# Attention pass: rotary, value and output splits moved off GpSimd to ScalarE and VectorE, with a new order of transposes, PV products and q/k turns in each step

A Trainium2 kernel in raw Bass, reviewed for correctness before it was run.

## The reference

~~~python
import numpy as np
import jax
import jax.numpy as jnp
def _softmax(x, axis=-1):
    return jax.nn.softmax(x, axis=axis)
def _gelu(x):
    return jax.nn.gelu(x, approximate=True)
def _silu(x):
    return jax.nn.silu(x)
def _sigmoid(x):
    return jax.nn.sigmoid(x)
def _layernorm(x, axis=-1, eps=1e-05):
    m = jnp.mean(x, axis=axis, keepdims=True)
    v = jnp.var(x, axis=axis, keepdims=True)
    return (x - m) / jnp.sqrt(v + eps)
def _scatter_add(tgt, idx, src, axis=0):
    return tgt.at[idx].add(src)
def _segment_sum(src, seg, n):
    return jax.ops.segment_sum(src, seg, n)
kernel_name = 'mk_adaln_d1_jaxref_r2_9c056e'
def setup_inputs(seed: int=0):
    np.random.seed(seed)
    _w = jnp.asarray
    def _L0_attn_setup():
        import jax, jax.numpy as jnp
        import numpy as np
        B, T, DM = (2, 1024, 512)
        DH = 128
        NH = DM // DH
        ROTARY_BASE = 10000.0
        def fractional_rope(x, base):
            dh = x.shape[-1]
            rot, skip = jnp.split(x, 2, axis=-1)
            width = rot.shape[-1]
            half = width // 2
            t = rot.shape[-2]
            positions = jnp.arange(t)[:, None]
            dims = jnp.arange(half)
            ang_freqs = jnp.power(base, -dims / half)[None, :]
            radians = positions * ang_freqs
            cos = jnp.cos(radians).astype(x.dtype)
            sin = jnp.sin(radians).astype(x.dtype)
            even, odd = jnp.split(rot, 2, axis=-1)
            r_even = even * cos - odd * sin
            r_odd = even * sin + odd * cos
            return jnp.concatenate([r_even, r_odd, skip], axis=-1)
        key = jax.random.key(seed)
        ks = jax.random.split(key, 5)
        scale = (1.0 / DM) ** 0.5
        x = jax.random.normal(ks[0], (B, T, DM), dtype=jnp.float32)
        wq = jax.random.normal(ks[1], (NH, DM, DH), dtype=jnp.float32) * scale
        wk = jax.random.normal(ks[2], (NH, DM, DH), dtype=jnp.float32) * scale
        wv = jax.random.normal(ks[3], (NH, DM, DH), dtype=jnp.float32) * scale
        wo = jax.random.normal(ks[4], (NH * DH, DM), dtype=jnp.float32) * (1.0 / (NH * DH)) ** 0.5
        return {'x': x, 'wq': wq, 'wk': wk, 'wv': wv, 'wo': wo}
    _L0_attn_in = _L0_attn_setup()
    def _L0_ffn_setup():
        import jax, jax.numpy as jnp
        import numpy as np
        HIDDEN = 512
        INTER = 2048
        key = jax.random.key(seed)
        k1, k2, k3, k4, k5 = jax.random.split(key, 5)
        hidden_states = jax.random.normal(k1, (4, 1024, HIDDEN), dtype=jnp.float32)
        W1 = jax.random.normal(k2, (HIDDEN, INTER), dtype=jnp.float32) * (1.0 / np.sqrt(HIDDEN))
        b1 = jax.random.normal(k3, (INTER,), dtype=jnp.float32) * 0.02
        W2 = jax.random.normal(k4, (INTER, HIDDEN), dtype=jnp.float32) * (1.0 / np.sqrt(INTER))
        b2 = jax.random.normal(k5, (HIDDEN,), dtype=jnp.float32) * 0.02
        return {'hidden_states': hidden_states, 'W1': W1, 'b1': b1, 'W2': W2, 'b2': b2}
    _L0_ffn_in = _L0_ffn_setup()
    _L0_c = _w((lambda *s: np.random.randn(*s).astype(np.float32) * 0.05)(8, 512))
    _L0_wmod = _w((lambda *s: np.random.randn(*s).astype(np.float32) * 0.05)(512, 6 * 512) * 512 ** (-0.5))
    _d = {'L0_attn_x': _L0_attn_in['x'], 'L0_attn_wq': _L0_attn_in['wq'], 'L0_attn_wk': _L0_attn_in['wk'], 'L0_attn_wv': _L0_attn_in['wv'], 'L0_attn_wo': _L0_attn_in['wo'], 'L0_ffn_W1': _L0_ffn_in['W1'], 'L0_ffn_b1': _L0_ffn_in['b1'], 'L0_ffn_W2': _L0_ffn_in['W2'], 'L0_ffn_b2': _L0_ffn_in['b2'], 'L0_c': _L0_c, 'L0_wmod': _L0_wmod}
    _x0 = _d['L0_attn_x']
    _d['L0_attn_x'] = jax.random.normal(jax.random.fold_in(jax.random.key(seed), 1), (8, 1024, 512), dtype=_x0.dtype)
    del _x0
    return _d
def reference(L0_attn_x, L0_attn_wq, L0_attn_wk, L0_attn_wv, L0_attn_wo, L0_ffn_W1, L0_ffn_b1, L0_ffn_W2, L0_ffn_b2, L0_c, L0_wmod):
    def _L0_attn_ref(x, wq, wk, wv, wo):
        import jax, jax.numpy as jnp
        import numpy as np
        B, T, DM = (2, 1024, 512)
        DH = 128
        NH = DM // DH
        ROTARY_BASE = 10000.0
        def fractional_rope(x, base):
            dh = x.shape[-1]
            rot, skip = jnp.split(x, 2, axis=-1)
            width = rot.shape[-1]
            half = width // 2
            t = rot.shape[-2]
            positions = jnp.arange(t)[:, None]
            dims = jnp.arange(half)
            ang_freqs = jnp.power(base, -dims / half)[None, :]
            radians = positions * ang_freqs
            cos = jnp.cos(radians).astype(x.dtype)
            sin = jnp.sin(radians).astype(x.dtype)
            even, odd = jnp.split(rot, 2, axis=-1)
            r_even = even * cos - odd * sin
            r_odd = even * sin + odd * cos
            return jnp.concatenate([r_even, r_odd, skip], axis=-1)
        b, t, dm = x.shape
        q = jnp.einsum('btd,hdk->bhtk', x, wq)
        k = jnp.einsum('btd,hdk->bhtk', x, wk)
        v = jnp.einsum('btd,hdk->bhtk', x, wv)
        q = fractional_rope(q, ROTARY_BASE)
        k = fractional_rope(k, ROTARY_BASE)
        inv_sqrt_dh = DH ** (-0.5)
        q = q * inv_sqrt_dh
        k = k * inv_sqrt_dh
        s = jnp.einsum('bhik,bhjk->bhij', q, k)
        i = jnp.arange(t)[:, None]
        j = jnp.arange(t)[None, :]
        mask = jnp.less(i, j).astype(s.dtype)
        s = s - 1e+30 * mask
        p = jax.nn.softmax(s, axis=-1)
        o = jnp.einsum('bhij,bhjv->bihv', p, v)
        o = jnp.reshape(o, (b, t, NH * DH))
        return jnp.einsum('bto,od->btd', o, wo)
    def _L0_ffn_ref(hidden_states, W1, b1, W2, b2):
        import jax, jax.numpy as jnp
        import numpy as np
        HIDDEN = 512
        INTER = 2048
        h = jax.nn.relu(jnp.einsum('bsh,hi->bsi', hidden_states, W1) + b1)
        return jnp.einsum('bsi,ih->bsh', h, W2) + b2
    x = L0_attn_x
    mod = (_silu(L0_c) @ L0_wmod).reshape(L0_c.shape[0], 6, 1, -1)
    sa, ca, ga, sb, cb, gb = (mod[:, 0], mod[:, 1], mod[:, 2], mod[:, 3], mod[:, 4], mod[:, 5])
    ga = (2 * (ga >= 0) - 1) * jnp.maximum(jnp.abs(ga), 0.25)
    gb = (2 * (gb >= 0) - 1) * jnp.maximum(jnp.abs(gb), 0.25)
    h = _layernorm(x, axis=-1) * (1 + ca) + sa
    x = x + ga * _L0_attn_ref(h, L0_attn_wq, L0_attn_wk, L0_attn_wv, L0_attn_wo)
    h = _layernorm(x, axis=-1) * (1 + cb) + sb
    x = x + gb * _L0_ffn_ref(h, L0_ffn_W1, L0_ffn_b1, L0_ffn_W2, L0_ffn_b2)
    return x
_drawn_inputs = setup_inputs
def setup_inputs(seed=0):
    import zlib
    import numpy as np
    out = dict(_drawn_inputs(seed))
    spreads = {}
    factors = {'L0_attn_wq': 8.0, 'L0_attn_wk': 8.0, 'L0_ffn_b1': 8.0, 'L0_ffn_b2': 8.0}
    for name, (base, spread) in spreads.items():
        noise = np.random.default_rng([zlib.crc32(name.encode()), seed]).standard_normal(out[name].shape)
        drawn = base * np.exp(spread * noise) if base else spread * noise
        out[name] = jnp.asarray(drawn.astype(out[name].dtype))
    for name, factor in factors.items():
        out[name] = (out[name] * factor).astype(out[name].dtype)
    return out
~~~

## The kernel before

This version passed the check below.

Parts that the change does not touch are left out, as marked.

~~~python
from contextlib import ExitStack
import numpy as np
import concourse.bass as bass
from concourse import mybir
F32 = mybir.dt.float32
F32R = mybir.dt.float32r
BF16 = mybir.dt.bfloat16
ALU = mybir.AluOpType
ACT = mybir.ActivationFunctionType
AX = mybir.AxisListType
P = 128
B, T, D = 8, 1024, 512
H, DH = 4, 128
INTER = 2048
KB = D // P
NT = T // P
IB = INTER // P
ROT = DH // 2
HALF = ROT // 2
QKV = 3 * DH
EPS = 1e-5
GATE_MIN = 0.25
MASKED = -1e30
STEPS = H * NT
CHUNKS = NT + NT // 2
GT = 4
GROUPS = NT // GT
SA, CA, GA, SB, CB, GB, B2G = range(7)
WO_STEP = [2, 3, 4, 6, 7, 8, 10, 11]
LN_STEP = STEPS - NT - 1
TAIL_STEPS = 14
# ... lines 32 to 35 left out
class Step:
# ... lines 37 to 44 left out
    def has_project(self, k):
        return self.kind in ("first", "middle") or (self.kind == "last" and k < STEPS - NT)
    def has_chunk(self, s):
        if s < 0:
            return not (self.kind == "first" and self.h == 0)
        if s < NT:
            return not (self.kind == "first" and self.h == 0)
        return self.kind != "tail"
    def chunk_count(self, s):
        return self.b * (H * CHUNKS) + self.h * CHUNKS + s + 1 - NT
    def chunk(self, s):
        if s < 0:
            return 0, GT - 1, (self.h + 1) % 2
# ... lines 58 to 73 left out
def prepare(nc, t, mod_table, w):
    with ExitStack() as ctx:
        def sb(name, shape, dt=F32):
            return ctx.enter_context(nc.sbuf_tensor(name, shape, dt))
        def sem(name):
            return ctx.enter_context(nc.semaphore(name))
# ... lines 80 to 91 left out
        acc = [ctx.enter_context(nc.psum_tensor(f"mod_acc{r}", [P, D], F32)) for r in range(6)]
# ... lines 93 to 106 left out
        def _(sp):
            for kb in range(KB):
                sp.dma_start(c_cols[:, kb, :], t["c"][:, kb * P:(kb + 1) * P].rearrange("b p -> p b"),
                             allow_slow_non_contiguous=True).then_inc(c_in, 16)
            sp.dma_start(w["cos"][:], t["cos"]).then_inc(const_in, 16)
            sp.dma_start(w["sin"][:], t["sin"]).then_inc(const_in, 16)
            sp.dma_start(w["ident"][:], t["ident"]).then_inc(const_in, 16)
            sp.dma_start(mask[:], t["mask"]).then_inc(const_in, 16)
            sp.dma_start(b2_rows[:], t["b2"].rearrange("(a d) -> a d", a=1).to_broadcast([B, D])).then_inc(const_in, 16)
            for k in range(KB):
                sp.dma_start(wmod[:, k, :], t["wmod"][k * P:(k + 1) * P, :]).then_inc(wmod_in[k], 16)
# ... lines 118 to 121 left out
        def _(act):
            for j in range(4):
                if j >= 2:
                    act.wait_ge(split, 2 * (j - 1))
                for kb in range(KB):
                    if j < 3:
                        src = sources[j][:, kb * P:(kb + 1) * P, :].rearrange("h p k -> p h k")
                        act.dma_start(stage[:, j % 2, kb, :, :], src).then_inc(stage_in[j % 2], 16)
                    else:
                        act.dma_start(stage[:, 1, kb, :, :].rearrange("p h k -> p (h k)"),
# ... lines 132 to 136 left out
        def _(dve):
# ... lines 138 to 165 left out
            link(dve.reciprocal(r_cols[:], d_cols[:]))
            dve.tensor_tensor(silu[:], c_cols[:], r_cols[:], ALU.mult).then_inc(silu_done, 1)
            for j in range(4):
                weights(j)
# ... lines 170 to 174 left out
            for j, r in enumerate((GA, GB)):
# ... lines 176 to 179 left out
                link(dve.scalar_tensor_tensor(out=rows[:, r, :], in0=sign[:, j, :], scalar=-1.0,
                                              in1=mag[:, j, :], op0=ALU.add, op1=ALU.mult))
            dve.tensor_tensor(rows[:, B2G, :], rows[:, GB, :], b2_rows[:], ALU.mult).then_inc(rows_done, 1)
        @block.tensor
        def _(pe):
# ... lines 185 to 191 left out
def attention(nc, t, mod_table, x1, w):
    x_tiles = t["x"].rearrange("b (i p) d -> b i p d", p=P)
    x1_tiles = x1.rearrange("b (i p) d -> b i p d", p=P)
    with ExitStack() as ctx:
        def sb(name, shape, dt=F32):
            return ctx.enter_context(nc.sbuf_tensor(name, shape, dt))
        def psum(name, shape):
            return ctx.enter_context(nc.psum_tensor(name, shape, F32))
        def sem(name):
            return ctx.enter_context(nc.semaphore(name))
# ... lines 202 to 320 left out
        def _(pe):
            def three(out, a_hi, a_lo, b_hi, b_lo, start, stop):
                pe.matmul(out, a_hi, b_hi, start=start, stop=False)
                pe.matmul(out, a_hi, b_lo, start=False, stop=False)
                return pe.matmul(out, a_lo, b_hi, start=False, stop=stop)
            def project(b, h, i, kbs):
                if kbs[0] == 0:
                    pe.wait_ge(hT_lo_done, b * NT + i + 1)
                    if not (isinstance(b, int) and b == 0 and h == 0 and i == 0):
                        pe.wait_ge(nat_copied, b * STEPS + h * NT + i)
                cols = slice(i * P, (i + 1) * P)
                for kb in kbs:
                    ins = three(qkv_ps[:, 0:QKV], hT_hi[:, kb, cols], hT_lo[:, kb, cols],
                                wqkv_hi[:, kb, h, :], wqkv_lo[:, kb, h, :], kb == 0, kb == KB - 1)
                if kbs[-1] == KB - 1:
                    ins.then_inc(qkv_done, 1)
            def turn(n, i):
                pe.wait_ge(rotated, n + 1)
                if not (isinstance(n, int) and n == 0):
                    pe.wait_ge(qk_lo_done, n)
                pe.transpose(turn_ps[:, 0:P], nat[:, i % 2, 0:DH], ident[:])
                pe.transpose(turn_ps[:, P:2 * P], nat[:, i % 2, DH:2 * DH], ident[:]).then_inc(turned, 1)
            def scores(st):
                i, par = st.i, st.h % 2
                pe.wait_ge(qk_lo_done, st.n + 1)
                if not (st.kind == "first" and st.k == 0):
                    pe.wait_ge(exp_done, st.n)
                q_cols = slice(i * P, (i + 1) * P)
                for c in range(0, (i + 1) * P, 512):
                    end = min((i + 1) * P, c + 512)
                    diagonal = end == (i + 1) * P
                    ins = three(s_ps[:, c:end], qT_hi[:, q_cols], qT_lo[:, q_cols],
                                kT_hi[:, par, c:end], kT_lo[:, par, c:end], True, not diagonal)
                    if diagonal:
                        ins = pe.matmul(s_ps[:, i * P:end], w["ident16"][:], w["mask16"][:],
                                        start=False, stop=True)
                ins.then_inc(scores_done, 1)
            def slot(st, s):
                if st.has_chunk(s - 1):
                    group, j, par = st.chunk(s - 1)
                    pe.wait_ge(pT_lo_done, st.chunk_count(s - 1))
                    if j == 0 and not (st.kind == "first" and st.h == 0):
                        before = st.b * (2 * H) + 2 * st.h + (0 if group == 0 else -1)
                        pe.wait_ge(oT_done, before)
                    c0 = max(0, j - GT * group) * P
                    buf = (s - 1) % 2
                    three(o_ps[:, c0:], v_hi[:, par, j, :], v_lo[:, par, j, :],
                          pT_hi[:, buf, c0:], pT_lo[:, buf, c0:], j == 0,
                          j == GT * group + GT - 1).then_inc(pv_done, 1)
                if s < CHUNKS and st.has_chunk(s):
                    group, j, _ = st.chunk(s)
                    last = GT * group + GT - 1
                    head = st.b * STEPS + (st.h - (1 if group == 1 else 0)) * NT
                    pe.wait_ge(probs_done, head + last + 1)
                    count = st.chunk_count(s)
                    if not (st.kind == "first" and st.h == 0 and s < NT + 2):
                        pe.wait_ge(pT_lo_done, count - 2)
                    for i in range(max(j, GT * group), GT * group + GT):
                        c = p_column(i) + j * P
                        o = (i - GT * group) * P
                        ins = pe.transpose(pT_ps[s % 2][:, o:o + P], probs[:, c:c + P], ident[:])
                    ins.then_inc(pT_done, 1)
            def turn_ln(b, i):
                pe.wait_ge(normed, b * NT + i + 1)
                if not (isinstance(b, int) and b == 0 and i == 0):
                    pe.wait_ge(hT_lo_done, b * NT + i)
                if i == 0 and not (isinstance(b, int) and b <= 1):
                    pe.wait_ge(gated_done, (b - 1) * NT)
                for kb in range(KB):
                    ins = pe.transpose(mix_ps[:, kb * P:(kb + 1) * P], x_ln[:, i % 2, kb * P:(kb + 1) * P], ident[:])
                ins.then_inc(ln_turned, 1)
            def output(b, i):
                pe.wait_ge(oT_lo_done, b * NT + i + 1)
                if i == 0:
                    if not (isinstance(b, int) and b == B - 1):
                        pe.wait_ge(hT_lo_done, (b + 2) * NT)
                else:
                    pe.wait_ge(gated_done, b * NT + i)
                for h in range(H):
                    ins = three(mix_ps[:], oT_tile_hi[:, h, :], oT_tile_lo[:, h, :],
                                wo_hi[:, h, :], wo_lo[:, h, :], h == 0, h == H - 1)
                ins.then_inc(y_done, 1)
            for i in range(NT):
                turn_ln(0, i)
                if i > 0:
                    project(0, 0, i - 1, range(KB))
                if i > 1:
                    turn(i - 2, i - 2)
            project(0, 0, NT - 1, range(KB))
            turn(NT - 2, NT - 2)
            def body(b, kind, steps):
                for k in range(steps):
                    st = Step(b, k, kind)
                    i = st.i
                    nb, nh = (b + 1, 0) if st.h == H - 1 else (b, st.h + 1)
                    if kind == "tail" and k >= NT:
                        for j in st.out:
                            output(b - 1, j)
                        continue
                    if st.scores:
                        if st.turn and i == 0:
                            turn(st.n + NT - 1, NT - 1)
                        scores(st)
                    todo = chunks_of(i)
                    slot(st, todo[0])
                    if st.project:
                        project(nb, nh, i, range(0, KB // 2))
                    if st.turn and i > 0:
                        turn(st.n + NT - 1, i - 1)
                    if len(todo) > 1:
                        slot(st, todo[1])
                    if st.project:
                        project(nb, nh, i, range(KB // 2, KB))
                    for j in st.out:
                        output(b - 1, j)
                    t_ln = st.ln(0)
                    if t_ln is not None:
                        turn_ln(b + 1, t_ln)
            batch_rows(pe, body)
        @block.scalar
        def _(act):
            def natural(n, i):
                act.wait_ge(qkv_done, n + 1)
                if not (isinstance(n, int) and n < 2):
                    act.wait_ge(turned, n - 1)
                    act.wait_ge(v_lo_done, n - 1)
                act.activation(nat[:, i % 2, :], qkv_ps[:, 0:QKV], ACT.Copy).then_inc(nat_copied, 1)
            def qk_hi(n, i, par):
                act.wait_ge(turned, n + 1)
                cols = slice(i * P, (i + 1) * P)
                act.activation(qT_hi[:, cols], turn_ps[:, 0:P], ACT.Copy)
                act.activation(kT_hi[:, par, cols], turn_ps[:, P:2 * P], ACT.Copy).then_inc(qk_hi_done, 1)
            def hT_hi_of(b, i):
                act.wait_ge(ln_turned, b * NT + i + 1)
                act.activation(hT_hi[:, :, i * P:(i + 1) * P], mix_ps[:].rearrange("p (k c) -> p k c", k=KB),
                               ACT.Copy).then_inc(hT_hi_done, 1)
            def pT_hi_of(st, s):
                if s < CHUNKS and st.has_chunk(s):
                    group, j, _ = st.chunk(s)
                    c0 = max(0, j - GT * group) * P
                    act.wait_ge(pT_done, st.chunk_count(s))
                    act.activation(pT_hi[:, s % 2, c0:], pT_ps[s % 2][:, c0:], ACT.Copy).then_inc(pT_hi_done, 1)
            def attended(st, s):
                if st.has_chunk(s - 1):
                    group, _, _ = st.chunk(s - 1)
                    act.wait_ge(pv_done, st.chunk_count(s - 1))
                    head = (st.h - 1) % H
                    if head == 0 and not (st.kind == "first"):
                        act.wait_ge(oT_lo_done, (st.b - 1) * NT + (group + 1) * GT)
                    act.activation(oT[:, head, group * GT * P:(group + 1) * GT * P], o_ps[:],
                                   ACT.Copy).then_inc(oT_done, 1)
            def exps(st):
                i = st.i
                W = (i + 1) * P
                act.wait_ge(max_done, st.n + 1)
                act.activation(probs[:, p_column(i):p_column(i) + W], s_ps[:, 0:W], ACT.Exp,
                               bias=neg_max[:, i:i + 1], accum_out=row_sum[:, i:i + 1]).then_inc(exp_done, 1)
            for i in range(NT):
                hT_hi_of(0, i)
                if i > 0:
                    natural(i - 1, i - 1)
                if i > 1:
                    qk_hi(i - 2, i - 2, 0)
            natural(NT - 1, NT - 1)
            qk_hi(NT - 2, NT - 2, 0)
            def body(b, kind, steps):
                for k in range(steps):
                    st = Step(b, k, kind)
                    i = st.i
                    if kind == "tail" and k > NT // 2:
                        continue
                    if st.turn and k > 0:
                        natural(st.n + NT - 1, (i - 1) % NT)
                    if st.turn and i == 0:
                        if k == 0 and kind != "first":
                            natural(st.n + NT - 1, NT - 1)
                        qk_hi(st.n + NT - 1, NT - 1, st.h % 2)
                    todo = chunks_of(i)
                    if i == 0:
                        attended(st, 0)
                    if i == NT // 2:
                        attended(st, NT)
                    if st.scores and len(todo) < 2:
                        exps(st)
                    pT_hi_of(st, todo[0])
                    if st.scores and len(todo) > 1:
                        exps(st)
                    if st.turn and i > 0:
                        qk_hi(st.n + NT - 1, i - 1, (st.h + 1) % 2)
                    if len(todo) > 1:
                        pT_hi_of(st, todo[1])
                    t_ln = st.ln(0)
                    if t_ln is not None:
                        hT_hi_of(b + 1, t_ln)
            batch_rows(act, body)
        @block.vector
        def _(dve):
            def ropes(n, i):
                dve.wait_ge(nat_copied, n + 1)
                if not (isinstance(n, int) and n == 0):
                    dve.wait_ge(rotated, n)
                qk = nat[:, i % 2, 0:2 * DH].rearrange("p (t c) -> p t c", t=2)[:, :, 0:ROT]
                cos = w["cos"][:, i:i + 1, :].to_broadcast([P, 2, ROT])
                sin = w["sin"][:, i:i + 1, :].to_broadcast([P, 2, ROT])
                dve.tensor_tensor(by_cos[:], qk, cos, ALU.mult)
                dve.tensor_tensor(by_sin[:], qk, sin, ALU.mult).then_inc(ropes_done, 1)
            def v_low(n, i, par):
                dve.wait_ge(v_hi_done, n + 1)
                dve.tensor_tensor(v_lo[:, par, i, :], nat[:, i % 2, 2 * DH:QKV], v_hi[:, par, i, :].bitcast(F32),
                                  ALU.subtract).then_inc(v_lo_done, 1)
            def qk_lo(n, i, par):
                dve.wait_ge(qk_hi_done, n + 1)
                cols = slice(i * P, (i + 1) * P)
                dve.tensor_tensor(qT_lo[:, cols], turn_ps[:, 0:P], qT_hi[:, cols].bitcast(F32), ALU.subtract)
                dve.tensor_tensor(kT_lo[:, par, cols], turn_ps[:, P:2 * P], kT_hi[:, par, cols].bitcast(F32),
                                  ALU.subtract).then_inc(qk_lo_done, 1)
            def hT_lo_of(b, i):
                dve.wait_ge(hT_hi_done, b * NT + i + 1)
                dve.tensor_tensor(hT_lo[:, :, i * P:(i + 1) * P], mix_ps[:].rearrange("p (k c) -> p k c", k=KB),
                                  hT_hi[:, :, i * P:(i + 1) * P].bitcast(F32), ALU.subtract).then_inc(hT_lo_done, 1)
            def pT_lo_of(st, s):
                if s < CHUNKS and st.has_chunk(s):
                    group, j, _ = st.chunk(s)
                    c0 = max(0, j - GT * group) * P
                    dve.wait_ge(pT_hi_done, st.chunk_count(s))
                    dve.tensor_tensor(pT_lo[:, s % 2, c0:], pT_ps[s % 2][:, c0:], pT_hi[:, s % 2, c0:].bitcast(F32),
                                      ALU.subtract).then_inc(pT_lo_done, 1)
            def maxima(st):
                i = st.i
                dve.wait_ge(scores_done, st.n + 1)
                dve.tensor_reduce(neg_max[:, i:i + 1], s_ps[:, 0:(i + 1) * P], AX.X, ALU.max,
                                  negate=True).then_inc(max_done, 1)
            def inverse(st):
# ... lines 554 to 560 left out
            def ln_apply(b, i):
# ... lines 562 to 565 left out
                dve.scalar_tensor_tensor(out=x, in0=x, scalar=mean_var[:, i % 2, 0:1], in1=row_ca[:],
                                         op0=ALU.subtract, op1=ALU.mult).then_inc(scaled, 1)
                dve.wait_ge(scaled, b * NT + i + 1)
                dve.wait_ge(rstd_done, b * NT + i + 1)
                dve.scalar_tensor_tensor(out=x, in0=x, scalar=rstd[:, i % 2, :], in1=row_sa[:],
                                         op0=ALU.mult, op1=ALU.add).then_inc(normed, 1)
            def gate(b, i):
                dve.wait_ge(y_done, b * NT + i + 1)
                if i == 0:
                    dve.wait_ge(ga_in, b * 16 + 16)
                if not (isinstance(b, int) and b == 0 and i == 0):
                    dve.wait_ge(x1_done, b * NT + i)
                dve.tensor_tensor(gated[:], mix_ps[:], row_ga[:], ALU.mult).then_inc(gated_done, 1)
            ln_stats(0, 0)
            for i in range(NT):
                ln_apply(0, i)
                if i + 1 < NT:
                    ln_stats(0, i + 1)
                hT_lo_of(0, i)
                if i > 0:
                    ropes(i - 1, i - 1)
                    v_low(i - 1, i - 1, 0)
                if i > 1:
                    qk_lo(i - 2, i - 2, 0)
            ropes(NT - 1, NT - 1)
            v_low(NT - 1, NT - 1, 0)
            qk_lo(NT - 2, NT - 2, 0)
            def body(b, kind, steps):
                for k in range(steps):
                    st = Step(b, k, kind)
                    i = st.i
                    if st.turn and (k > 0 or kind != "first"):
                        n = st.n + NT - 1
                        par = (st.h if i == 0 else st.h + 1) % 2
                        ropes(n, (i - 1) % NT)
                        v_low(n, (i - 1) % NT, par)
                    if st.turn and i == 0:
                        qk_lo(st.n + NT - 1, NT - 1, st.h % 2)
                    if kind != "first":
                        for j in [j for j, s in enumerate(WO_STEP) if s + 1 == k]:
                            gate(b - 1, j)
                    if kind == "tail" and k >= NT:
                        continue
                    todo = chunks_of(i)
                    if st.scores:
                        maxima(st)
                    pT_lo_of(st, todo[0])
                    if st.scores:
                        inverse(st)
                    if st.turn and i > 0:
                        qk_lo(st.n + NT - 1, i - 1, (st.h + 1) % 2)
                    t_ln = st.ln(0)
                    if t_ln is not None:
                        ln_apply(b + 1, t_ln)
                    if len(todo) > 1:
                        pT_lo_of(st, todo[1])
                    if t_ln is not None:
                        hT_lo_of(b + 1, t_ln)
                    t_ln = st.ln(-1)
                    if t_ln is not None:
                        ln_stats(b + 1, t_ln)
            batch_rows(dve, body)
        @block.gpsimd
        def _(pool):
            pool.memset(minus_half[:], -0.5).then_inc(half_set, 1)
            pool.wait_ge(half_set, 1)
            def rotate(n, i):
                pool.wait_ge(ropes_done, n + 1)
                qk = nat[:, i % 2, 0:2 * DH].rearrange("p (t c) -> p t c", t=2)
                even, odd = slice(0, HALF), slice(HALF, ROT)
                pool.tensor_tensor(qk[:, :, even], by_cos[:, :, even], by_sin[:, :, odd], ALU.add)
                pool.tensor_tensor(qk[:, :, odd], by_cos[:, :, odd], by_sin[:, :, even], ALU.add).then_inc(rotated, 1)
            def v_high(n, i, par):
                wait_alone(pool, nat_copied, n + 1, half_set, 1)
                pool.tensor_scalar(v_hi[:, par, i, :], nat[:, i % 2, 2 * DH:QKV], 1.0, None,
                                   ALU.mult).then_inc(v_hi_done, 1)
            def normalise(st):
                i = st.i
                wait_alone(pool, inv_done, st.n + 1, half_set, 1)
                p = probs[:, p_column(i):p_column(i + 1)]
                pool.tensor_scalar(p, p, inv_sum[:, i:i + 1], None, ALU.mult).then_inc(probs_done, 1)
            def inverse_deviation(b, i):
                wait_alone(pool, mv_done, b * NT + i + 1, half_set, 1)
                pool.tensor_scalar(rstd[:, i % 2, :], mean_var[:, i % 2, 1:2], EPS, None, ALU.add).then_inc(eps_done, 1)
                pool.wait_ge(eps_done, b * NT + i + 1)
                pool.tensor_tensor(rstd[:, i % 2, :], rstd[:, i % 2, :], minus_half[:], ALU.pow).then_inc(rstd_done, 1)
            def split_output(b, i):
                group_done = b * (2 * H) + 2 * H - 1 + i // GT
                wait_alone(pool, oT_done, group_done, half_set, 1)
                if not (isinstance(b, int) and b == 0 and i == 0):
                    pool.wait_ge(y_done, b * NT + i)
                src = oT[:, :, i * P:(i + 1) * P]
                pool.tensor_scalar(oT_tile_hi[:], src, 1.0, None, ALU.mult).then_inc(oT_hi_done, 1)
                pool.wait_ge(oT_hi_done, b * NT + i + 1)
                pool.tensor_tensor(oT_tile_lo[:], src, oT_tile_hi[:].bitcast(F32), ALU.subtract).then_inc(oT_lo_done, 1)
            def residual(b, i):
                pool.wait_ge(gated_done, b * NT + i + 1)
                pool.wait_ge(x_res_in[i % 2], b * (NT // 2 * 16) + (i // 2 + 1) * 16)
                x = x_res[:, i % 2, :]
                pool.tensor_tensor(x, x, gated[:], ALU.add).then_inc(x1_done, 1)
            for i in range(NT):
                inverse_deviation(0, i)
                if i > 0:
                    v_high(i - 1, i - 1, 0)
                    rotate(i - 1, i - 1)
            v_high(NT - 1, NT - 1, 0)
            rotate(NT - 1, NT - 1)
            def body(b, kind, steps):
                for k in range(steps):
                    st = Step(b, k, kind)
                    i = st.i
                    if st.turn and (k > 0 or kind != "first"):
                        n = st.n + NT - 1
                        par = (st.h if i == 0 else st.h + 1) % 2
                        v_high(n, (i - 1) % NT, par)
                        rotate(n, (i - 1) % NT)
                    if kind != "first":
                        for j in [j for j, s in enumerate(WO_STEP) if s + 1 == k]:
                            residual(b - 1, j)
                    for j in st.out:
                        split_output(b - 1, j)
                    if st.scores:
                        normalise(st)
                    t_ln = st.ln(-1)
                    if t_ln is not None:
                        inverse_deviation(b + 1, t_ln)
            batch_rows(pool, body)
def ffn(nc, t, mod_table, x1, out):
    x1_groups = x1.rearrange("b (g i p) d -> b g p i d", p=P, i=GT)
    out_groups = out.rearrange("b (g i p) d -> b g p i d", p=P, i=GT)
    N = GT * P
    LN_SLOT = [4, 7, 10, 13]
    with ExitStack() as ctx:
        def sb(name, shape, dt=F32):
            return ctx.enter_context(nc.sbuf_tensor(name, shape, dt))
        def psum(name):
            return ctx.enter_context(nc.psum_tensor(name, [P, 512], F32))
        def sem(name):
            return ctx.enter_context(nc.semaphore(name))
# ... lines 705 to 756 left out
        PIECES = 2 * KB
# ... lines 758 to 770 left out
        def _(sp):
# ... lines 772 to 785 left out
            def store(b, g):
                wait_alone(sp, summed, tiles(b, g) + GT, gb_in, 16)
                sp.dma_start(out_groups[b, g], x[:, g, :, :]).then_inc(out_done[g], 16)
            sp.dma_start(ident[:], t["ident"]).then_inc(const_in, 16)
            sp.dma_start(b1_cols[:], t["b1"].rearrange("(i p) -> p i", p=P),
                         allow_slow_non_contiguous=True).then_inc(const_in, 16)
            for j in range(PIECES):
# ... lines 793 to 797 left out
                else:
                    stage = x[:, j % 2, :, :]
                    src = t["W2"].rearrange("(q i p) d -> q p i d", p=P, i=GT)[j - KB]
                sp.dma_start(stage, src).then_inc(stage_in[j % 2], 16)
            sp.wait_ge(w_made, PIECES)
            load_ln_rows(0)
# ... lines 804 to 822 left out
        def _(pe):
            def three(out_ps, a_hi, a_lo, b_hi, b_lo, start, stop):
                pe.matmul(out_ps, a_hi, b_hi, start=start, stop=False)
                pe.matmul(out_ps, a_hi, b_lo, start=False, stop=False)
                return pe.matmul(out_ps, a_lo, b_hi, start=False, stop=stop)
            def turn(b, g, j):
                n = tiles(b, g) + j
                pe.wait_ge(normed, n + 1)
# ... lines 831 to 875 left out
        def _(act):
            act.wait_ge(const_in, 32)
            def hT_hi_of(b, g, j):
                act.wait_ge(ln_turned, tiles(b, g) + j + 1)
                act.activation(hT_hi[:, g, :, j * P:(j + 1) * P], ln_ps[:].rearrange("p (k c) -> p k c", k=KB),
                               ACT.Copy).then_inc(hT_hi_done, 1)
            def activate(b, g, i):
                n = b * (GROUPS * IB) + g * IB + i
# ... lines 884 to 898 left out
        def _(dve):
            def split_weights(j):
# ... lines 901 to 904 left out
                else:
                    src = x[:, j % 2, :, :]
                    q = (j - KB) * GT
                    hi, lo = w2_hi[:, q:q + GT, :], w2_lo[:, q:q + GT, :]
                dve.tensor_copy(hi, src).then_inc(hi_made, 1)
                dve.wait_ge(hi_made, j + 1)
                dve.tensor_tensor(lo, src, hi.bitcast(F32), ALU.subtract).then_inc(w_made, 1)
            def ln_stats(b, g, j):
                n = tiles(b, g) + j
# ... lines 914 to 918 left out
            def ln_apply(b, g, j):
# ... lines 920 to 925 left out
                dve.scalar_tensor_tensor(out=xn[:, j % 2, :], in0=x[:, g, j, :], scalar=mean_var[:, j % 2, 0:1],
                                         in1=row_cb[:], op0=ALU.subtract, op1=ALU.mult).then_inc(scaled, 1)
                dve.wait_ge(scaled, n + 1)
                dve.wait_ge(rstd_done, n + 1)
                dve.scalar_tensor_tensor(out=xn[:, j % 2, :], in0=xn[:, j % 2, :], scalar=rstd[:, j % 2, :],
                                         in1=row_sb[:], op0=ALU.mult, op1=ALU.add).then_inc(normed, 1)
            def hT_lo_of(b, g, j):
                cols = slice(j * P, (j + 1) * P)
                dve.wait_ge(hT_hi_done, tiles(b, g) + j + 1)
                dve.tensor_tensor(hT_lo[:, g, :, cols], ln_ps[:].rearrange("p (k c) -> p k c", k=KB),
                                  hT_hi[:, g, :, cols].bitcast(F32), ALU.subtract).then_inc(hT_lo_done, 1)
            def a_low(b, g, i):
                n = b * (GROUPS * IB) + g * IB + i
                dve.wait_ge(relu_done, n + 1)
                dve.tensor_tensor(aT_lo[:, i % 2, :], relu[:, i % 2, :], aT_hi[:, i % 2, :].bitcast(F32),
                                  ALU.subtract).then_inc(a_lo_done, 1)
            def gate(b, g, j):
                n = tiles(b, g) + j
# ... lines 944 to 946 left out
                if not (isinstance(n, int) and n < 2):
                    dve.wait_ge(summed, n - 1)
                dve.tensor_tensor(gated[:, j % 2, :], z_ps[j][:], row_gb[:], ALU.mult).then_inc(z_out, 1)
            for j in range(PIECES):
                split_weights(j)
# ... lines 952 to 975 left out
        def _(pool):
            pool.memset(minus_half[:], -0.5).then_inc(half_set, 1)
            pool.wait_ge(half_set, 1)
            def inverse_deviation(b, g, j):
                n = tiles(b, g) + j
                wait_alone(pool, mv_done, n + 1, half_set, 1)
                pool.tensor_scalar(rstd[:, j % 2, :], mean_var[:, j % 2, 1:2], EPS, None, ALU.add).then_inc(eps_done, 1)
                pool.wait_ge(eps_done, n + 1)
                pool.tensor_tensor(rstd[:, j % 2, :], rstd[:, j % 2, :], minus_half[:], ALU.pow).then_inc(rstd_done, 1)
            def bias(b, g, j):
                pool.wait_ge(normed, tiles(b, g) + j + 1)
                pool.tensor_tensor(x[:, g, j, :], x[:, g, j, :], row_b2g[:], ALU.add).then_inc(biased, 1)
            def residual(b, g, j):
                n = tiles(b, g) + j
                pool.wait_ge(z_out, n + 1)
                pool.wait_ge(biased, n + 1)
                pool.tensor_tensor(x[:, g, j, :], x[:, g, j, :], gated[:, j % 2, :], ALU.add).then_inc(summed, 1)
            for j in range(GT):
                inverse_deviation(0, 0, j)
# ... lines 995 to 1007 left out
def build(nc, t, out):
    mod_table = nc.dram_tensor("mod_table", [B, 7, D], F32, kind="Internal").ap()
    x1 = nc.dram_tensor("x1", [B, T, D], F32, kind="Internal").ap()
    with ExitStack() as ctx:
        def sb(name, shape, dt=F32):
            return ctx.enter_context(nc.sbuf_tensor(name, shape, dt))
        w = {
            "wqkv_hi": sb("wqkv_hi", [P, KB, H, QKV], F32R), "wqkv_lo": sb("wqkv_lo", [P, KB, H, QKV], F32R),
            "wo_hi": sb("wo_hi", [P, H, D], F32R), "wo_lo": sb("wo_lo", [P, H, D], F32R),
            "cos": sb("cos", [P, NT, ROT]), "sin": sb("sin", [P, NT, ROT]),
            "ident": sb("ident", [P, P]), "ident16": sb("ident16", [P, P], BF16), "mask16": sb("mask16", [P, P], BF16),
        }
        prepare(nc, t, mod_table, w)
        attention(nc, t, mod_table, x1, w)
    ffn(nc, t, mod_table, x1, out)
def tables():
    freqs = np.power(np.float32(10000.0), -np.arange(HALF, dtype=np.float32) / np.float32(HALF)).astype(np.float32)
    radians = np.arange(T, dtype=np.float32)[:, None] * freqs[None, :]
    cos, sin = np.cos(radians).astype(np.float32), np.sin(radians).astype(np.float32)
    by_tile = lambda a: np.ascontiguousarray(a.reshape(NT, P, ROT).transpose(1, 0, 2))
    upper = np.triu(np.ones((P, P), np.float32), 1)
    return {
        "cos": by_tile(np.concatenate([cos, cos], 1)), "sin": by_tile(np.concatenate([sin, -sin], 1)), "ident": np.eye(P, dtype=np.float32),
        "mask": upper * np.float32(MASKED),
    }
_NAMES = {"L0_attn_x": "x", "L0_attn_wq": "wq", "L0_attn_wk": "wk", "L0_attn_wv": "wv", "L0_attn_wo": "wo",
          "L0_ffn_W1": "W1", "L0_ffn_b1": "b1", "L0_ffn_W2": "W2", "L0_ffn_b2": "b2", "L0_c": "c", "L0_wmod": "wmod"}
def kernel(**inputs):
    import concourse.bacc as bacc
    from concourse.bass_utils import run_bass_kernel_spmd
    nc = bacc.Bacc("TRN2", target_bir_lowering=False, num_devices=1)
    arrays, t = {}, {}
    named = {short: np.ascontiguousarray(inputs[name]) for name, short in _NAMES.items()}
    for short, a in {**named, **tables()}.items():
        arrays[f"in_{short}"] = a
        t[short] = nc.dram_tensor(f"in_{short}", a.shape, mybir.dt.from_np(a.dtype), kind="ExternalInput").ap()
    out = nc.dram_tensor("out", (B, T, D), F32, kind="ExternalOutput").ap()
    build(nc, t, out)
    r = run_bass_kernel_spmd(nc, [arrays], core_ids=[0])
    return r.results[0]["out"]
~~~

## The change

The change takes elementwise work away from GpSimd in the attention loop. The high parts of v and of the output tile become ScalarE copies, while the rotary add and the low part of the output tile move to VectorE, with the sine table re-signed so that a single add finishes the rotation. On TensorE each slot now issues the transposes of chunk `s` before the PV product of chunk `s - 1`, and the q/k turn moves to the end of the step. PE should then wait less for the split of the chunk it has just transposed.

~~~diff
--- before.py
+++ after.py
@@ -355,19 +355,8 @@
                         ins = pe.matmul(s_ps[:, i * P:end], w["ident16"][:], w["mask16"][:],
                                         start=False, stop=True)
                 ins.then_inc(scores_done, 1)
             def slot(st, s):
-                if st.has_chunk(s - 1):
-                    group, j, par = st.chunk(s - 1)
-                    pe.wait_ge(pT_lo_done, st.chunk_count(s - 1))
-                    if j == 0 and not (st.kind == "first" and st.h == 0):
-                        before = st.b * (2 * H) + 2 * st.h + (0 if group == 0 else -1)
-                        pe.wait_ge(oT_done, before)
-                    c0 = max(0, j - GT * group) * P
-                    buf = (s - 1) % 2
-                    three(o_ps[:, c0:], v_hi[:, par, j, :], v_lo[:, par, j, :],
-                          pT_hi[:, buf, c0:], pT_lo[:, buf, c0:], j == 0,
-                          j == GT * group + GT - 1).then_inc(pv_done, 1)
                 if s < CHUNKS and st.has_chunk(s):
                     group, j, _ = st.chunk(s)
                     last = GT * group + GT - 1
                     head = st.b * STEPS + (st.h - (1 if group == 1 else 0)) * NT
@@ -379,8 +368,19 @@
                         c = p_column(i) + j * P
                         o = (i - GT * group) * P
                         ins = pe.transpose(pT_ps[s % 2][:, o:o + P], probs[:, c:c + P], ident[:])
                     ins.then_inc(pT_done, 1)
+                if st.has_chunk(s - 1):
+                    group, j, par = st.chunk(s - 1)
+                    pe.wait_ge(pT_lo_done, st.chunk_count(s - 1))
+                    if j == 0 and not (st.kind == "first" and st.h == 0):
+                        before = st.b * (2 * H) + 2 * st.h + (0 if group == 0 else -1)
+                        pe.wait_ge(oT_done, before)
+                    c0 = max(0, j - GT * group) * P
+                    buf = (s - 1) % 2
+                    three(o_ps[:, c0:], v_hi[:, par, j, :], v_lo[:, par, j, :],
+                          pT_hi[:, buf, c0:], pT_lo[:, buf, c0:], j == 0,
+                          j == GT * group + GT - 1).then_inc(pv_done, 1)
             def turn_ln(b, i):
                 pe.wait_ge(normed, b * NT + i + 1)
                 if not (isinstance(b, int) and b == 0 and i == 0):
                     pe.wait_ge(hT_lo_done, b * NT + i)
@@ -417,21 +417,19 @@
                         for j in st.out:
                             output(b - 1, j)
                         continue
                     if st.scores:
-                        if st.turn and i == 0:
-                            turn(st.n + NT - 1, NT - 1)
                         scores(st)
                     todo = chunks_of(i)
                     slot(st, todo[0])
                     if st.project:
                         project(nb, nh, i, range(0, KB // 2))
-                    if st.turn and i > 0:
-                        turn(st.n + NT - 1, i - 1)
                     if len(todo) > 1:
                         slot(st, todo[1])
                     if st.project:
                         project(nb, nh, i, range(KB // 2, KB))
+                    if st.turn:
+                        turn(st.n + NT - 1, (i - 1) % NT)
                     for j in st.out:
                         output(b - 1, j)
                     t_ln = st.ln(0)
                     if t_ln is not None:
@@ -444,8 +442,16 @@
                 if not (isinstance(n, int) and n < 2):
                     act.wait_ge(turned, n - 1)
                     act.wait_ge(v_lo_done, n - 1)
                 act.activation(nat[:, i % 2, :], qkv_ps[:, 0:QKV], ACT.Copy).then_inc(nat_copied, 1)
+            def v_high(n, i, par):
+                act.wait_ge(nat_copied, n + 1)
+                act.activation(v_hi[:, par, i, :], nat[:, i % 2, 2 * DH:QKV], ACT.Copy).then_inc(v_hi_done, 1)
+            def oT_tile_hi_of(b, i):
+                act.wait_ge(oT_done, b * (2 * H) + 2 * H - 1 + i // GT)
+                if not (isinstance(b, int) and b == 0 and i == 0):
+                    act.wait_ge(y_done, b * NT + i)
+                act.activation(oT_tile_hi[:], oT[:, :, i * P:(i + 1) * P], ACT.Copy).then_inc(oT_hi_done, 1)
             def qk_hi(n, i, par):
                 act.wait_ge(turned, n + 1)
                 cols = slice(i * P, (i + 1) * P)
                 act.activation(qT_hi[:, cols], turn_ps[:, 0:P], ACT.Copy)
@@ -478,24 +484,26 @@
             for i in range(NT):
                 hT_hi_of(0, i)
                 if i > 0:
                     natural(i - 1, i - 1)
+                    v_high(i - 1, i - 1, 0)
                 if i > 1:
                     qk_hi(i - 2, i - 2, 0)
             natural(NT - 1, NT - 1)
+            v_high(NT - 1, NT - 1, 0)
             qk_hi(NT - 2, NT - 2, 0)
             def body(b, kind, steps):
                 for k in range(steps):
                     st = Step(b, k, kind)
                     i = st.i
+                    if st.turn and (k > 0 or kind != "first"):
+                        n = st.n + NT - 1
+                        natural(n, (i - 1) % NT)
+                        v_high(n, (i - 1) % NT, (st.h + (i > 0)) % 2)
+                    for j in st.out:
+                        oT_tile_hi_of(b - 1, j)
                     if kind == "tail" and k > NT // 2:
                         continue
-                    if st.turn and k > 0:
-                        natural(st.n + NT - 1, (i - 1) % NT)
-                    if st.turn and i == 0:
-                        if k == 0 and kind != "first":
-                            natural(st.n + NT - 1, NT - 1)
-                        qk_hi(st.n + NT - 1, NT - 1, st.h % 2)
                     todo = chunks_of(i)
                     if i == 0:
                         attended(st, 0)
                     if i == NT // 2:
@@ -504,27 +512,31 @@
                         exps(st)
                     pT_hi_of(st, todo[0])
                     if st.scores and len(todo) > 1:
                         exps(st)
-                    if st.turn and i > 0:
-                        qk_hi(st.n + NT - 1, i - 1, (st.h + 1) % 2)
                     if len(todo) > 1:
                         pT_hi_of(st, todo[1])
+                    if st.turn:
+                        qk_hi(st.n + NT - 1, (i - 1) % NT, (st.h + (i > 0)) % 2)
                     t_ln = st.ln(0)
                     if t_ln is not None:
                         hT_hi_of(b + 1, t_ln)
             batch_rows(act, body)
         @block.vector
         def _(dve):
             def ropes(n, i):
                 dve.wait_ge(nat_copied, n + 1)
-                if not (isinstance(n, int) and n == 0):
-                    dve.wait_ge(rotated, n)
-                qk = nat[:, i % 2, 0:2 * DH].rearrange("p (t c) -> p t c", t=2)[:, :, 0:ROT]
-                cos = w["cos"][:, i:i + 1, :].to_broadcast([P, 2, ROT])
-                sin = w["sin"][:, i:i + 1, :].to_broadcast([P, 2, ROT])
-                dve.tensor_tensor(by_cos[:], qk, cos, ALU.mult)
-                dve.tensor_tensor(by_sin[:], qk, sin, ALU.mult).then_inc(ropes_done, 1)
+                qk = nat[:, i % 2, 0:2 * DH].rearrange("p (t c) -> p t c", t=2)
+                even, odd = slice(0, HALF), slice(HALF, ROT)
+                def table(name, part):
+                    return w[name][:, i:i + 1, part].to_broadcast([P, 2, part.stop - part.start])
+                dve.tensor_tensor(by_cos[:], qk[:, :, 0:ROT], table("cos", slice(0, ROT)), ALU.mult)
+                dve.tensor_tensor(by_sin[:, :, even], qk[:, :, odd], table("sin", even), ALU.mult)
+                dve.tensor_tensor(by_sin[:, :, odd], qk[:, :, even], table("sin", odd), ALU.mult).then_inc(ropes_done, 1)
+            def rotate(n, i):
+                dve.wait_ge(ropes_done, n + 1)
+                qk = nat[:, i % 2, 0:2 * DH].rearrange("p (t c) -> p t c", t=2)
+                dve.tensor_tensor(qk[:, :, 0:ROT], by_cos[:], by_sin[:], ALU.add).then_inc(rotated, 1)
             def v_low(n, i, par):
                 dve.wait_ge(v_hi_done, n + 1)
                 dve.tensor_tensor(v_lo[:, par, i, :], nat[:, i % 2, 2 * DH:QKV], v_hi[:, par, i, :].bitcast(F32),
                                   ALU.subtract).then_inc(v_lo_done, 1)
@@ -568,8 +580,12 @@
                 dve.wait_ge(scaled, b * NT + i + 1)
                 dve.wait_ge(rstd_done, b * NT + i + 1)
                 dve.scalar_tensor_tensor(out=x, in0=x, scalar=rstd[:, i % 2, :], in1=row_sa[:],
                                          op0=ALU.mult, op1=ALU.add).then_inc(normed, 1)
+            def oT_tile_lo_of(b, i):
+                dve.wait_ge(oT_hi_done, b * NT + i + 1)
+                dve.tensor_tensor(oT_tile_lo[:], oT[:, :, i * P:(i + 1) * P], oT_tile_hi[:].bitcast(F32),
+                                  ALU.subtract).then_inc(oT_lo_done, 1)
             def gate(b, i):
                 dve.wait_ge(y_done, b * NT + i + 1)
                 if i == 0:
                     dve.wait_ge(ga_in, b * 16 + 16)
@@ -584,12 +600,14 @@
                 hT_lo_of(0, i)
                 if i > 0:
                     ropes(i - 1, i - 1)
                     v_low(i - 1, i - 1, 0)
+                    rotate(i - 1, i - 1)
                 if i > 1:
                     qk_lo(i - 2, i - 2, 0)
             ropes(NT - 1, NT - 1)
             v_low(NT - 1, NT - 1, 0)
+            rotate(NT - 1, NT - 1)
             qk_lo(NT - 2, NT - 2, 0)
             def body(b, kind, steps):
                 for k in range(steps):
                     st = Step(b, k, kind)
@@ -598,10 +616,11 @@
                         n = st.n + NT - 1
                         par = (st.h if i == 0 else st.h + 1) % 2
                         ropes(n, (i - 1) % NT)
                         v_low(n, (i - 1) % NT, par)
-                    if st.turn and i == 0:
-                        qk_lo(st.n + NT - 1, NT - 1, st.h % 2)
+                        rotate(n, (i - 1) % NT)
+                    for j in st.out:
+                        oT_tile_lo_of(b - 1, j)
                     if kind != "first":
                         for j in [j for j, s in enumerate(WO_STEP) if s + 1 == k]:
                             gate(b - 1, j)
                     if kind == "tail" and k >= NT:
@@ -611,15 +630,15 @@
                         maxima(st)
                     pT_lo_of(st, todo[0])
                     if st.scores:
                         inverse(st)
-                    if st.turn and i > 0:
-                        qk_lo(st.n + NT - 1, i - 1, (st.h + 1) % 2)
                     t_ln = st.ln(0)
                     if t_ln is not None:
                         ln_apply(b + 1, t_ln)
                     if len(todo) > 1:
                         pT_lo_of(st, todo[1])
+                    if st.turn:
+                        qk_lo(st.n + NT - 1, (i - 1) % NT, (st.h + (i > 0)) % 2)
                     if t_ln is not None:
                         hT_lo_of(b + 1, t_ln)
                     t_ln = st.ln(-1)
                     if t_ln is not None:
@@ -628,18 +647,8 @@
         @block.gpsimd
         def _(pool):
             pool.memset(minus_half[:], -0.5).then_inc(half_set, 1)
             pool.wait_ge(half_set, 1)
-            def rotate(n, i):
-                pool.wait_ge(ropes_done, n + 1)
-                qk = nat[:, i % 2, 0:2 * DH].rearrange("p (t c) -> p t c", t=2)
-                even, odd = slice(0, HALF), slice(HALF, ROT)
-                pool.tensor_tensor(qk[:, :, even], by_cos[:, :, even], by_sin[:, :, odd], ALU.add)
-                pool.tensor_tensor(qk[:, :, odd], by_cos[:, :, odd], by_sin[:, :, even], ALU.add).then_inc(rotated, 1)
-            def v_high(n, i, par):
-                wait_alone(pool, nat_copied, n + 1, half_set, 1)
-                pool.tensor_scalar(v_hi[:, par, i, :], nat[:, i % 2, 2 * DH:QKV], 1.0, None,
-                                   ALU.mult).then_inc(v_hi_done, 1)
             def normalise(st):
                 i = st.i
                 wait_alone(pool, inv_done, st.n + 1, half_set, 1)
                 p = probs[:, p_column(i):p_column(i + 1)]
@@ -648,43 +657,22 @@
                 wait_alone(pool, mv_done, b * NT + i + 1, half_set, 1)
                 pool.tensor_scalar(rstd[:, i % 2, :], mean_var[:, i % 2, 1:2], EPS, None, ALU.add).then_inc(eps_done, 1)
                 pool.wait_ge(eps_done, b * NT + i + 1)
                 pool.tensor_tensor(rstd[:, i % 2, :], rstd[:, i % 2, :], minus_half[:], ALU.pow).then_inc(rstd_done, 1)
-            def split_output(b, i):
-                group_done = b * (2 * H) + 2 * H - 1 + i // GT
-                wait_alone(pool, oT_done, group_done, half_set, 1)
-                if not (isinstance(b, int) and b == 0 and i == 0):
-                    pool.wait_ge(y_done, b * NT + i)
-                src = oT[:, :, i * P:(i + 1) * P]
-                pool.tensor_scalar(oT_tile_hi[:], src, 1.0, None, ALU.mult).then_inc(oT_hi_done, 1)
-                pool.wait_ge(oT_hi_done, b * NT + i + 1)
-                pool.tensor_tensor(oT_tile_lo[:], src, oT_tile_hi[:].bitcast(F32), ALU.subtract).then_inc(oT_lo_done, 1)
             def residual(b, i):
                 pool.wait_ge(gated_done, b * NT + i + 1)
                 pool.wait_ge(x_res_in[i % 2], b * (NT // 2 * 16) + (i // 2 + 1) * 16)
                 x = x_res[:, i % 2, :]
                 pool.tensor_tensor(x, x, gated[:], ALU.add).then_inc(x1_done, 1)
             for i in range(NT):
                 inverse_deviation(0, i)
-                if i > 0:
-                    v_high(i - 1, i - 1, 0)
-                    rotate(i - 1, i - 1)
-            v_high(NT - 1, NT - 1, 0)
-            rotate(NT - 1, NT - 1)
             def body(b, kind, steps):
                 for k in range(steps):
                     st = Step(b, k, kind)
                     i = st.i
-                    if st.turn and (k > 0 or kind != "first"):
-                        n = st.n + NT - 1
-                        par = (st.h if i == 0 else st.h + 1) % 2
-                        v_high(n, (i - 1) % NT, par)
-                        rotate(n, (i - 1) % NT)
                     if kind != "first":
                         for j in [j for j, s in enumerate(WO_STEP) if s + 1 == k]:
                             residual(b - 1, j)
-                    for j in st.out:
-                        split_output(b - 1, j)
                     if st.scores:
                         normalise(st)
                     t_ln = st.ln(-1)
                     if t_ln is not None:
@@ -1026,9 +1014,9 @@
     cos, sin = np.cos(radians).astype(np.float32), np.sin(radians).astype(np.float32)
     by_tile = lambda a: np.ascontiguousarray(a.reshape(NT, P, ROT).transpose(1, 0, 2))
     upper = np.triu(np.ones((P, P), np.float32), 1)
     return {
-        "cos": by_tile(np.concatenate([cos, cos], 1)), "sin": by_tile(np.concatenate([sin, -sin], 1)), "ident": np.eye(P, dtype=np.float32),
+        "cos": by_tile(np.concatenate([cos, cos], 1)), "sin": by_tile(np.concatenate([-sin, sin], 1)), "ident": np.eye(P, dtype=np.float32),
         "mask": upper * np.float32(MASKED),
     }
 _NAMES = {"L0_attn_x": "x", "L0_attn_wq": "wq", "L0_attn_wk": "wk", "L0_attn_wv": "wv", "L0_attn_wo": "wo",
           "L0_ffn_W1": "W1", "L0_ffn_b1": "b1", "L0_ffn_W2": "W2", "L0_ffn_b2": "b2", "L0_c": "c", "L0_wmod": "wmod"}
~~~

## The check

The check is the build for the chip, then a run in the instruction-level simulator with its race detector on. The run must end, and the outputs must be finite and agree with the reference within bounds. The ways it can end:

A. it passes
B. a data race: two accesses to the same memory (SBUF, PSUM or DRAM) that nothing orders, a PSUM bank conflict among them
C. a semaphore race: a wait that different increments can meet, or an increment or clear that is not ordered with a wait and can change what the wait sees
D. deadlock or hang: instructions wait on each other for ever, whether the build finds the cycle, the simulator stops, or the run times out
E. NaN or inf turns up in an output or on the way
F. wrong values: finite, but they differ from the reference by more than the check allows
G. a read of memory that was never written or still holds another tile's data, or an access out of bounds
H. the build refuses the kernel: no space, an operand or instruction that the hardware rules do not allow, or a check of the builder such as low-precision accumulation
I. the chip stops the program with an error

## The review, before the run

The hidden `Step` and `chunks_of` are inferred from their uses: two slots per step for i = 0..3 (s = 0..7, group 1 of the previous head) and one per step for i = 4..7 (s = 8..11, group 0 of this head).

**Slot reorder, `pT_hi`/`pT_lo`/`pT_ps`.** Previously `pT_done` for s implied PV(s-1); now it implies only PV(s-2), issued in slot s-1. `pT_hi_of(s)` overwrites buffer `s % 2`, last read by PV(s-2), so that is enough. Across heads, PV(-1) reads buffer 1 in slot 0 and T(1) comes in slot 1. `pT_ps[s % 2]` is still held by `pe.wait_ge(pT_lo_done, count - 2)`.

**Slot reorder, deadlock.**
- At i = 0, T(0) waits for `probs_done` of the previous head's tile 7, which needs only earlier steps. PV(-1) then releases `attended(st, 0)`, and slot 1's PV(0) waits for `oT_done` at 8b+2h-1, exactly the count after that copy.
- At i = 4, T(8) needs tile 3's probs from step 3, PV(7) needs `pT_lo` from step 3, and `attended(st, NT)` follows.
- In the first head, slots 8 and 9 skip the buffer wait correctly.

**Turn at the end of the step.** `turn(st.n + NT - 1, ...)` needs `rotate` from the top of DVE's same step and `qk_lo` from the step before. `qk_hi` and `qk_lo` follow in the same step on ACT and DVE. Scores need only `qk_lo_done >= n + 1`, met long before. Tile 7 of head h is turned at (h,0) and read at (h,7). The old q tile was read by earlier scores in PE order. In the first batch, step 0 performs turn 7 and skips `natural`, matching the prologue.

**`nat` buffers.** `natural(n)` waits for `turned` and `v_lo_done` at n-1, which cover turn, rotate, ropes, `v_high` and `v_low` of n-2. `v_high` waits on `nat_copied` for its own engine's write.

**`v_hi` reuse.** Tile 0 is rewritten at (h,1) after `qkv_done` of step (h,0). PE issues that after slot 1, which holds PV(0). Later tiles have more slack.

**Output tile.** `oT_tile_hi_of` at steps 2, 3, 4, 6 needs `oT_done` 8b+7 (copied at k = 0). At 7, 8, 10, 11 it needs 8b+8 (k = 4). ACT therefore never waits on its own future. `y_done` at b*NT+i is the preceding output, from an earlier PE step. `oT_tile_lo` is ordered by `oT_hi_done`, and `attended` still waits on `oT_lo_done` (4 at k = 8, 8 at k = 12). In the tail, both new calls stand before the `continue`, so steps 6 to 11 are served.

**DVE output and gate order.** Where both fall in one step, `oT_tile_lo_of(j)` precedes `gate(j-1)`. It needs output j-1, which needs gate j-2 from an earlier step, so there is no cycle.

**Rotary arithmetic.** The table is now `[-sin, sin]`. `by_sin` even is odd·(-sin) and `by_sin` odd is even·sin, so the sum gives even·cos - odd·sin and odd·cos + even·sin. The sine broadcasts are [P,1,32] to [P,2,32] and the written slices are disjoint.

**Dtypes and access.** ACT Copy into F32R is already used for `qT_hi`. DVE reads `oT` and `oT_tile_hi`, both SBUF. PSUM tensors and their banks are unchanged.

**GpSimd order removed.** `rstd` is still ordered: `mv_done` for i+2 follows `ln_apply(i)` on DVE.

**Least trusted place.** `ropes` dropped `dve.wait_ge(rotated, n)`. `by_cos` and `by_sin` are single buffers, now read and rewritten by the same engine. In the main loop, `qk_lo(n)` waits on `qk_hi_done`, which follows `rotated`, so the reuse is closed by semaphores. Within the prologue loop the `scaled` wait closes it.

After that loop, `rotate(6)` is followed by `qk_lo(5)` and then `ropes(7)`. No semaphore covers that pair; only DVE program order does. It is a write after a read on an in-order engine. The Trainium skill's "VectorE: DVE Perf Modes" page warns about same-engine read-after-write, and that case is covered here by `ropes_done`. Same-engine order should suffice.

Chances: A 0.81, B 0.08, C 0.01, D 0.05, E 0.01, F 0.02, G 0.01, H 0.01, I 0.00.

Forecast: A

## The result

The version failed with a data race.

~~~text
RaceCondition: Single-core race (core 0)
WRITE(by_cos) without proper synchronization with prior op READ(by_cos) which is DVE instruction #137, but this WRITE is only synchronized with DVE instructions through #135.
Prior Instruction I-6960 : DVE TensorTensor wait:S[ropes_done]>=7 out=[dt.float32@qkv_natural_set:[[768, 128], [128, 2], [1, 64]]] in=[dt.float32@by_cos_set:[[128, 128], [1, 128]], dt.float32@by_sin_set:[[128, 128], [1, 128]]] op=AluOpType.add  update:S[rotated]++1
Current Instruction I-6965 : DVE TensorTensor wait:S[nat_copied]>=8 out=[dt.float32@by_cos_set:[[128, 128], [1, 128]]] in=[dt.float32@qkv_natural_set+384:[[768, 128], [128, 2], [1, 64]], dt.float32@cos_set+448:[[512, 128], [0, 2], [1, 64]]] op=AluOpType.mult 
~~~

## The repair

A later version passed the same check. Against the failing version:

~~~diff
--- before.py
+++ after.py
@@ -519,18 +519,20 @@
                         qk_hi(st.n + NT - 1, (i - 1) % NT, (st.h + (i > 0)) % 2)
                     t_ln = st.ln(0)
                     if t_ln is not None:
                         hT_hi_of(b + 1, t_ln)
             batch_rows(act, body)
         @block.vector
         def _(dve):
             def ropes(n, i):
                 dve.wait_ge(nat_copied, n + 1)
+                if not (isinstance(n, int) and n == 0):
+                    dve.wait_ge(rotated, n)
                 qk = nat[:, i % 2, 0:2 * DH].rearrange("p (t c) -> p t c", t=2)
                 even, odd = slice(0, HALF), slice(HALF, ROT)
                 def table(name, part):
                     return w[name][:, i:i + 1, part].to_broadcast([P, 2, part.stop - part.start])
                 dve.tensor_tensor(by_cos[:], qk[:, :, 0:ROT], table("cos", slice(0, ROT)), ALU.mult)
                 dve.tensor_tensor(by_sin[:, :, even], qk[:, :, odd], table("sin", even), ALU.mult)
                 dve.tensor_tensor(by_sin[:, :, odd], qk[:, :, even], table("sin", odd), ALU.mult).then_inc(ropes_done, 1)
             def rotate(n, i):
                 dve.wait_ge(ropes_done, n + 1)
~~~

## Why

**The fault.** Before the change, `rotate` ran on GpSimd, and `ropes` on VectorE, for every `n` but 0, waited with `dve.wait_ge(rotated, n)` before its multiplies. That wait kept `by_cos` and `by_sin` from being rewritten before the previous rotation had read them. The change moved `rotate` to VectorE and dropped the wait. Both tensors exist once, so every `ropes(n)` after the first overwrites what `rotate(n - 1)` reads.

**The pair in the message.** The prior instruction waits on `ropes_done` >= 7. With `dve.wait_ge(ropes_done, n + 1)` that is `rotate(6)`. The current instruction waits on `nat_copied` >= 8, which is `ropes(7)`. Its cosine offset agrees: 448 is 7 rows of 64. The pair is therefore the last trip of the opening loop and the code straight after it. The VectorE order there is `ropes(6)`, `v_low(6)`, `rotate(6)`, `qk_lo(5)`, `ropes(7)`.

**Why nothing orders it.** The following waits stand nearest to the write, and none reaches `rotate(6)`:
- `rotate(6)` itself waits on `ropes_done` >= 7, set by the last multiply of `ropes(6)`. `ropes` ends with that multiply, then come one instruction for `v_low` and one for `rotate`. If `rotate(6)` is #137, the multiply is #135, which matches "only synchronized with DVE instructions through #135".
- `qk_lo(5)` waits on `qk_hi_done` >= 6. That leads through `qk_hi(5)` and `turn(5)` to `rotated` >= 6, which is `rotate(5)`.
- `ropes(7)` waits on `nat_copied` >= 8. `natural(7)` waits for `turned` and `v_lo_done` at 6, the work of tile 5, and for `qkv_done` at 8. `project(0, 0, 7)` in turn needs `hT_lo_done` >= 8, and `hT_lo_of(0, 7)` comes before `ropes(6)`.

**Why other trips are not named.** Inside the opening loop, `ln_apply` waits on `scaled`, which a later VectorE instruction than the previous `rotate` increments. By the code, that covers `ropes(1)` to `ropes(6)`, and the message names none of them. In the main loop, by the code alone, `qk_lo(n)` waits on `qk_hi_done`, which follows `turn(n)` and so `rotated` >= n + 1. The pair after the loop has neither cover.

**The repair.** Its only two lines restore `dve.wait_ge(rotated, n)` with the exception for `n == 0`. For `n = 7` the wait needs 7 increments, and the seventh is attached to `rotate(6)`, so it fires when that read has completed. This is a real ordering edge, not a way to silence the check. It precedes all three multiplies, so the `by_sin` rewrites are ordered too. It cannot block for ever, because `rotate(n - 1)` comes earlier on the same engine. The repair touches none of the slot reorder, the late turn, the ScalarE splits or the sine table, and the check then passed.

**Not settled.** The failing run reports one pair only, so whether `by_sin` would have been reported next is not shown. A wait placed only before the `ropes(NT - 1, NT - 1)` call after the loop would, by the reasoning above, also order this pair; not run.

## On a chip

No harm on a chip is shown. The Trainium skill's "VectorE: DVE Perf Modes" page reports stale data for a read after a write with no semaphore between consecutive VectorE instructions and says one intervening instruction removes it; this is a write after a read, with the two subtractions of `qk_lo(5)` in between on a strict FIFO engine. Harm therefore looks unlikely, but no run on a chip settles it.

## The review in hindsight

The review found the exact pair and then let it go. It wrote "No semaphore covers that pair; only DVE program order does", and concluded "Same-engine order should suffice." It named the cause as its least trusted place but chose A and gave B 0.08.

The unchecked assumption was that the race detector takes an engine's program order as ordering for a write after a read. The review held every other trip to a stricter standard: it closed the main loop through `qk_hi_done` and the opening loop through `scaled`. It relaxed that standard for the one pair where no wait could be found. The check defines a race as two accesses that nothing orders, with the detector on.

The remark that the same-engine read-after-write "is covered here by `ropes_done`" is right but concerns another pair. That wait orders `rotate(6)` after `ropes(6)`. It says nothing about `ropes(7)` after `rotate(6)`.

Before any run, the deleted line `dve.wait_ge(rotated, n)` posed the question directly: which wait now stands for it on each trip? Counting `qk_hi_done` >= 6 back to `rotate(5)` leaves tile 6 uncovered.

## What to carry to other kernels

When a consumer moves onto its producer's engine, the wait that guarded reuse of the shared buffer should not be dropped on the strength of program order: this detector reported a write after a read on one engine. For each deleted wait, name the remaining semaphore that covers each trip, and count separately the calls written out after a loop, where a wait inside the loop body may no longer help. An ordering that holds only through an unrelated wait breaks where that wait is absent.
